# A change to a kernel

A Trainium2 kernel in raw Bass. Each change is traced through the code before it is run; then its result is given, and at the end why.

## The inputs

The reference program's inputs, by name, type and shape:

~~~text
x: float32 [3125, 128]
src: int32 [100000]
dst: int32 [100000]
edge_attr_64: float32 [100000, 64]
edge_type_16: int32 [100000]
L0_gnn_We1: float32 [320, 32]
L0_gnn_be1: float32 [32]
L0_gnn_We2: float32 [32, 128]
L0_gnn_be2: float32 [128]
L0_gnn_Wn1: float32 [256, 64]
L0_gnn_bn1: float32 [64]
L0_gnn_Wn2: float32 [64, 128]
L0_gnn_bn2: float32 [128]
L1_gnn_W: float32 [128, 128]
L1_gnn_a_src: float32 [4, 32]
L1_gnn_a_tgt: float32 [4, 32]
L2_gnn_W: float32 [128, 128]
L2_gnn_a_left: float32 [16, 8]
L2_gnn_a_right: float32 [16, 8]
L2_gnn_bias: float32 [128]
L3_gnn_bases: float32 [8, 128, 128]
L3_gnn_coefficients: float32 [16, 8]
L3_gnn_w_self: float32 [128, 128]
~~~

## The kernel

This version passes the check below. Parts that the changes do not touch are left out, as marked.

~~~python
import math
from contextlib import ExitStack
from itertools import chain
import concourse.bass as bass
from concourse import mybir
ALU = mybir.AluOpType
ACT = mybir.ActivationFunctionType
AX = mybir.AxisListType
F32 = mybir.dt.float32
I32 = mybir.dt.int32
BF16 = mybir.dt.bfloat16
SP, DVE, ACTE, PEE = mybir.EngineType.SP, mybir.EngineType.DVE, mybir.EngineType.Activation, mybir.EngineType.PE
F16 = mybir.dt.float16
P = 128
N_NODES = 3125
N_BINS = -(-N_NODES // P)
N_ROWS = N_BINS * P
FULL = N_NODES // P
LAST = N_NODES - FULL * P
D = 128
# ... lines 21 to 23 left out
TILES = 4
BLOCK = TILES * P
HALF_TILES = TILES // 2
HALF = HALF_TILES * P
UNROLL = 16
GROUP = 8
WIDE = 2 * GROUP
N_FULL = -(-N_EDGES // HALF)
N_MAIN = -(-N_EDGES // BLOCK)
N_EXTRA = N_BINS - 1
N_BLOCKS = N_MAIN + N_EXTRA // 2
N_HALVES = 2 * N_BLOCKS
EXTRA = 2 * N_MAIN
# ... lines 37 to 39 left out
N_REL, N_BASES = 16, 8
HID1, HID2 = 32, 64
IN_D = EDGE_D + HID1
EPS = 1e-5
BIG = 1e30
DW = 4
WORDS = 1024
N_TILES = N_BLOCKS * TILES
KEY_BIT, INDEX_BIT = 18, 2
# ... lines 49 to 52 left out
MIXED = IN_TURN = list(range(N_BLOCKS))
def real_halves(o):
    return [h for h in range(2) if o >= N_MAIN or 2 * o + h < N_FULL]
def real_tiles(o):
    return [t for t in range(TILES) if t // HALF_TILES in real_halves(o) and (o < N_MAIN or t % HALF_TILES == 0)]
def half_width(o):
    return P if o >= N_MAIN else HALF
# ... lines 60 to 67 stand in the diff
        for lag, fn in stages:
            if 0 <= k - lag < N_BLOCKS:
                fn(k - lag, (k - lag) // UNROLL, (k - lag) % UNROLL)
        if k >= first:
            next(extra, None)
    for _ in extra:
        pass
def pipeline(eng, stages, unroll=UNROLL):
    deepest = max(lag for lag, _ in stages)
    for step in range(N_BLOCKS + deepest):
        for lag, fn in stages:
            k = step - lag
            if 0 <= k < N_BLOCKS:
                fn(k, k // unroll, k % unroll)
class Shared:
    pass
class Chain:
    def __init__(self, eng, sem):
        self.eng, self.sem, self.n = eng, sem, 0
    def do(self, ins):
        self.n += 1
        ins.then_inc(self.sem, 1)
        self.eng.wait_ge(self.sem, self.n)
class Core:
# ... lines 92 to 100 left out
    def sb(self, name, shape, dt=F32):
        return self.ctx.enter_context(self.nc.sbuf_tensor(f"{self.tag}_{name}", shape, dt))
    def ps(self, name, shape=(P, 512)):
        return self.ctx.enter_context(self.nc.psum_tensor(f"{self.tag}_ps_{name}", list(shape), F32))
    def sem(self, name):
        self.taken.append(self.nc.alloc_semaphore(name=f"{self.tag}_s_{name}"))
        return self.taken[-1]
    def sems(self, name, n):
        return [self.sem(f"{name}{i}") for i in range(n)]
    def block(self):
        return self.ctx.enter_context(self.nc.Block())
def constants(nc, g):
    with Core(nc, "con") as c:
        s_c = c.sem("c")
# ... lines 115 to 163 left out
def block_tables(v, ch, g, sort, turn, bins_i, bins_f, starts):
# ... lines 165 to 173 left out
    yield v.sem_inc(s_row, 1)
# ... lines 175 to 196 left out
def source_words(v, g, s_ord, s_res, s_src):
# ... lines 198 to 207 left out
        ins = v.tensor_single_scalar(p_i[:, bit:bit + 1], p_i[:, 0:1], bit, ALU.logical_shift_right)
# ... lines 209 to 221 left out
    for _ in range(SRC_AT - 4):
        yield
    v.wait_ge(s_src, 48)
    src_i, dst_i, type_i, mixed = g.source
# ... lines 226 to 261 left out
def relation_weights(v, g, s_in, s_wall):
    v.wait_ge(s_in, 32)
    per_base = g.coef[:].rearrange("p (r b) -> p r b", b=N_BASES)
    wide, n = [D, 4, D], 0
# ... lines 266 to 278 left out
def sort_rows(v, ch, here, there, width):
    size = 2
    while size <= width:
# ... lines 282 to 286 left out
        here, there = there, here
        step = half // 2
        while step:
# ... lines 290 to 292 left out
            here, there = there, here
# ... lines 294 to 307 left out
def ordered_rows(v, g, s_ord, n):
    here, there = g.words_in[:].bitcast(F32), g.words[:].bitcast(F32)
    size = 2
    while size <= WORDS:
        step = size // 2
        while step:
# ... lines 314 to 316 left out
            here, there, step = there, here, step // 2
# ... lines 318 to 324 left out
    here, there = g.words[:].bitcast(F32), g.words_in[:].bitcast(F32)
    scratch = g.H[:].rearrange("p a f -> p (a f)")
    other, turned = scratch[:, 0:WORDS], scratch[:, WORDS:2 * WORDS]
# ... lines 328 to 348 left out
        here, there = there, here
# ... lines 350 to 357 left out
    here, there = g.words, g.words_in
# ... lines 359 to 375 left out
SORT_K = N_MAIN // 2
# ... lines 377 to 387 left out
        ins = v.scalar_tensor_tensor(sort.pick[:, a % PICKS, :], sort.rank[:], sort.base[0:SORT_P, a:a + 1],
                                     sort.in_bin[0], ALU.add, ALU.mult)
# ... lines 390 to 403 left out
    parts = [(g.rec_d[:, 2 * first:2 * n, :].rearrange("p (k t) w -> p k (t w)", t=HALF_TILES),
              dram[first * HALF:n * HALF, :].rearrange("(k p t) w -> p k (t w)", p=P, t=HALF_TILES))]
# ... lines 406 to 425 left out
        spare = c.sb("spare", [SORT_K, 12 * BLOCK + 1], I32)[:]
        mixed, tidy = (spare[:, n * BLOCK * DW:(n + 1) * BLOCK * DW].rearrange("p (e w) -> p e w", w=DW) for n in range(2))
# ... lines 428 to 439 left out
        ht, stage = c.sb("ht", [D, N_ROWS]), c.sb("stage", [P, N_BINS, HID1])
# ... lines 441 to 681 left out
THREE = [range(a, min(a + 3, N_BINS)) for a in range(0, N_BINS, 3)]
def span(bins):
    return slice(bins[0], bins[-1] + 1)
class Norm:
# ... lines 686 to 689 left out
        self.s_own, self.s_fin, self.s_var, self.s_std, self.s_rstd, self.s_h, self.s_shares = (
            c.sem(n) for n in "own fin var std rstd h shares".split())
    def begin(self, v):
        g = self.g
        self.ch = Chain(v, self.s_own)
# ... lines 695 to 704 left out
        g, ch, here = self.g, self.ch, span(THREE[n])
# ... lines 706 to 722 left out
    def add_shares(self, gp):
        for n, bins in enumerate(THREE):
            there = self.g.X[:, span(bins), :]
# ... lines 726 to 736 left out
        here = span(THREE[n])
        act.activation(self.g.std[:, here], self.mv[:, here, 1], ACT.Sqrt, bias=self.eps[:]).then_inc(self.s_std, 1)
    def scales(self, v, n):
        here = span(THREE[n])
# ... lines 741 to 758 left out
        mm = pe.transpose(p_t[n % len(p_t)][:, i * P:(i + 1) * P], g.H[:, a, :], g.ident[:])
# ... lines 760 to 764 left out
def attention_nodes(nc, g, layer, tables):
    heads = 4 if layer == 1 else 8
    f, wide = D // heads, D + 2 * heads
    with Core(nc, f"n{layer}") as c:
        norm = Norm(nc, c, g, layer)
        ht, w = c.sb("ht", [D, N_ROWS]), c.sb("w", [D, wide])
        prod = c.sb("prod", [D, 2, heads, f])
        whole = c.sb("stage", [P, N_BINS, tables.shape[-1]])
        stage = whole[:, :, 0:heads * (f + 1)].rearrange("p a (h f) -> p a h f", h=heads)
        p_t, p_m, p_w = [c.ps(f"t{i}") for i in range(2)], [c.ps(f"m{i}") for i in range(2)], c.ps("w")
        s_t, s_tc, s_w, s_wc, s_m, s_mc, s_row, s_one, s_prod = (
            c.sem(n) for n in "t tc w wc m mc row one prod".split())
        block = c.block()
        @block.vector
        def _(v):
# ... lines 780 to 783 left out
            rows = g.a1 if layer == 1 else g.a2
            order = "p s (h f) -> p s h f" if layer == 1 else "p s (f h) -> p s h f"
# ... lines 786 to 790 left out
            v.tensor_reduce(w[:, D:wide].rearrange("p (s h) -> p s h", s=2), prod[:], AX.X, ALU.add).then_inc(s_wc, 1)
# ... lines 792 to 799 left out
        def _(act):
            for n in range(len(THREE) + 3):
# ... lines 802 to 807 left out
                if 0 <= n - 3:
                    m, here = n - 3, span(THREE[n - 3])
                    act.wait_ge(s_m, m + 1)
                    made = p_m[m % 2][:, 0:len(THREE[m]) * wide].rearrange("p (a w) -> p a w", w=wide)
# ... lines 812 to 814 left out
                    act.copy(g.tgt[:, here, 0:heads], made[:, :, D + heads:wide]).then_inc(s_mc, 1)
        @block.tensor
        def _(pe):
            if layer == 2:
                pe.transpose(p_w[:, 0:D], g.w2[:], g.ident[:]).then_inc(s_w, 1)
# ... lines 820 to 834 left out
        def _(gp):
            if layer == 1:
                gp.memset(stage[:, :, :, f], 1.0).then_inc(s_one, 1)
            norm.clear(gp)
        @block.sync
        def _(sp):
            if layer == 1:
                sp.wait_ge(s_one, 1)
            rows = tables.rearrange("(a n) f -> n a f", a=N_BINS)
            for n in range(2, len(THREE), 3):
                here = slice(THREE[n - 2][0], THREE[n][-1] + 1)
                sp.wait_ge(s_mc, n + 1)
                sp.dma_start(rows[:, here, :], whole[:, here, :]).then_inc(s_row, 16)
# ... lines 848 to 850 left out
def ge(eng, sem, value):
    if isinstance(value, int) and value <= 0:
        return
    eng.wait_ge(sem, value)
AT_ONCE = 4
def halves_of(nc, engine, table, order, most):
    held = {}
    def read(halves):
        return nc.values_load_multi_w_load_instructions(
            table[0:1, halves], [engine], min_val=0, max_val=most,
            skip_runtime_bounds_check_because="the table is clipped to this range where it is made")[1]
    def two(k):
        o = order[k]
# ... lines 864 to 871 stand in the diff
    def two(o):
        e = 2 * (o - N_MAIN)
        return enumerate(nc.values_load_multi_w_load_instructions(
            table[0:1, e:e + 2], [engine], min_val=0, max_val=N_EDGES - P,
            skip_runtime_bounds_check_because="the table is clipped to this range where it is made")[1])
    return two
def tick(eng, sem):
    eng.sem_inc(sem, 1)
def gather_stage(gp, offsets, row, table, s_free, s_g, order, ready=None):
    def gather(k, q, b):
        ge(gp, s_free, k - (UNROLL - 1))
        if ready:
            ready(k)
        for t in real_tiles(order[k]):
            gp.indirect_dma_start(row[b][:, t, :], None, table,
                                  bass.IndirectOffsetOnAxis(offsets(order[k], t), axis=0)).then_inc(s_g[b], 16)
    return gather
def source_of(g, word=0):
    return lambda o, t: g.rec_d[:, o * TILES + t, word:word + 1]
def last_halves(v, ch, g, c):
    ends, odd = g.ends, g.odd[:]
    own, more, at = c.sb("own", [P, N_BINS]), c.sb("more", [P, N_EXTRA]), c.sb("at", [P, N_EXTRA])
# ... lines 894 to 902 left out
def edge_mlp(nc, g, args, edge_attr, edges_dram, rec_d_dram):
    with Core(nc, "mlp") as c:
        hot = [c.sb(f"hot{b}", [P, TILES, P]) for b in range(RING)]
        row = [c.sb(f"row{b}", [P, TILES, IN_D]) for b in range(UNROLL)]
# ... lines 907 to 918 left out
        s_g, s_tick = c.sems("g", UNROLL), c.sem("tick")
        (s_init, s_hot, s_turn, s_turned, s_dst, s_h1, s_h1r, s_em, s_emr, s_h2, s_h2r, s_nm, s_nmr,
         s_sum, s_acc) = (c.sem(n) for n in
                          "init hot turn turned dst h1 h1r em emr h2 h2r nm nmr sum acc".split())
        s_e, s_r, s_aim = c.sems("e", UNROLL), c.sems("r", LAPS), c.sems("aim", UNROLL)
        s_x = c.sems("x", N_BLOCKS - N_MAIN)
        s_loc, s_hot_t, s_q, s_neg, s_ord, s_res, s_src = (
            c.sem(n) for n in "loc hot_t q neg ord res src".split())
# ... lines 927 to 941 left out
        def _(gp):
            gp.sem_inc(s_init, 1)
# ... lines 944 to 956 left out
        def _(sp):
            unsorted = sp.value_load(g.unsorted[0:1, 0:1], min_val=0, max_val=1)
            starts = starts_of(nc, SP, g.start)
            def load_records(k, dram):
# ... lines 961 to 965 left out
                if 2 <= k < 2 + N_BLOCKS - N_MAIN:
                    extra = N_MAIN + k - 2
                    for h, start in starts(extra):
                        at = (2 * extra + h) * HALF_TILES
# ... lines 970 to 972 left out
            def load_run(k, q, b):
# ... lines 974 to 982 left out
                else:
                    for h in real_halves(o):
                        at, tiles = (2 * o + h) * HALF, slice(h * HALF_TILES, (h + 1) * HALF_TILES)
# ... lines 986 to 1012 left out
        def _(act):
            def turned(k, q, b):
                act.wait_ge(s_turn, k + 1)
                ge(act, s_h1, k - 1)
                wide = half_width(MIXED[k])
                act.copy(by_half(row_t[b % 2])[:, :, 0:wide], by_half(p_row)[0:IN_D, :, 0:wide]).then_inc(s_turned, 1)
            def h1_relu(k, q, b):
                act.wait_ge(s_h1, k + 1)
                ge(act, s_em, k - 1)
                wide = half_width(MIXED[k])
                act.activation(h1[b % 2][:, 0:wide], p_h1[0:2 * HID1, 0:wide], ACT.Relu).then_inc(s_h1r, 1)
            def em_relu(k, q, b):
                act.wait_ge(s_em, k + 1)
                ge(act, s_h2, k - 1)
                wide = half_width(MIXED[k])
                act.activation(by_half(em[b % 2])[:, :, 0:wide], p_em[:, :, 0:wide], ACT.Relu,
                               bias=g.be2[:]).then_inc(s_emr, 1)
            def h2_relu(k, q, b):
                act.wait_ge(s_h2, k + 1)
                ge(act, s_nm, k - 1)
                wide = half_width(MIXED[k])
# ... lines 1034 to 1036 left out
        def _(pe):
# ... lines 1038 to 1046 left out
            def sides(k):
                wide = half_width(MIXED[k])
                return [(n, slice(n * HALF, n * HALF + wide), p_h2[n * HID2:(n + 1) * HID2, 0:wide]) for n in range(2)]
            def firsts(k):
                wide = half_width(MIXED[k])
# ... lines 1052 to 1087 left out
            def mm_nm(k, q, b):
# ... lines 1089 to 1091 left out
                for t in range(2):
                    for n in range(2):
                        if n * HALF_TILES + t not in real_tiles(MIXED[k]):
                            continue
                        rows = slice(n * HID2, (n + 1) * HID2)
# ... lines 1097 to 1099 left out
            def mm_sum(k, q, b):
# ... lines 1101 to 1107 left out
                mm.then_inc(s_sum, 1)
            pipeline(pe, [(1, turn), (3, mm_h2), (2, mm_h1), (4, mm_sum), (2, mm_em), (3, mm_nm), (2, mm_q)])
        @block.vector
        def _(v):
# ... lines 1112 to 1115 left out
            v.sem_inc(s_init, 1)
            last_halves(v, ch, g, c)
            v.wait_ge(s_init, 2)
            def localize(k, q, b):
                o = MIXED[k]
                records(v)(k)
                target = g.rec_d[:, o * TILES:(o + 1) * TILES, 1].bitcast(F32).rearrange("p (h t) -> p h t", h=2)
                shift = g.shift[:, 2 * o:2 * o + 2].unsqueeze(2).broadcast_to([P, 2, HALF_TILES])
                v.tensor_tensor(target, target, shift, ALU.add).then_inc(s_loc, 1)
# ... lines 1125 to 1156 left out
RING = 4
# ... lines 1158 to 1166 left out
def bring_aims(sp, dst, starts, aim, o, s_aim):
    if o >= N_MAIN:
        for h, start in starts(o):
            sp.dma_start(aim[:, h * HALF:h * HALF + P], dst[bass.ds(start, P)].partition_broadcast(P)).then_inc(s_aim, 16)
    else:
        n = min(BLOCK, N_EDGES - o * BLOCK)
        sp.dma_start(aim[:, 0:n], dst[o * BLOCK:o * BLOCK + n].partition_broadcast(P)).then_inc(s_aim, 32)
def add_sum(nc, v, g, bin_of, p_sum, width, ring, s_sum, s_acc, s_tick):
    bins = halves_of(nc, DVE, bin_of, MIXED, N_BINS - 1)
    def fn(k, q, b):
        bank = p_sum if ring == 1 else p_sum[b % ring]
        tick(v, s_tick)
        both = bins(k)
        v.wait_ge(s_sum, k + 1)
        for h, a in both:
            ge(v, s_acc, 2 * k + h)
            there = g.acc[:, bass.ds(a, 1), 0:width]
            v.tensor_tensor(there, there, half_sum(bank, h, width).unsqueeze(1), ALU.add).then_inc(s_acc, 3 - len(both) if h == 0 else 1)
    return fn
WORD_RUNS = [(n, min(n + 32, EXTRA)) for n in range(0, EXTRA, 32)]
DECODED_FIRST, DECODE_EVERY = 3, 12
def word_run(g, n):
# ... lines 1189 to 1219 stand in the diff
        for b in range(N_BASES):
            ch.do(v.tensor_tensor(prod, one, per_base[:, b].unsqueeze(1).broadcast_to(wide), ALU.mult))
            ch.do(v.tensor_reduce(g.mixes[:, here, b], prod, AX.X, ALU.add))
def relation(nc, g, args, tables, out):
    with Core(nc, "rel") as c:
        norm = Norm(nc, c, g, 3)
        ht = g.rec_d[:].rearrange("p a w -> p (a w)").bitcast(F32)[:, 0:N_ROWS]
        ring, banks = 3, 4
        stage = c.sb("stage", [P, ring, N_REL * D])
        sort = Shared()
        sort.blocks_i = c.sb("blocks_i", [P, N_BINS], I32)
        sort.blocks, sort.upto, sort.step = (c.sb(n, [P, N_BINS]) for n in ("blocks", "upto", "step"))
        sort.past, sort.cols = c.sb("past", [N_BINS, EXTRA]), c.sb("cols", [N_BINS, 1])
        sort.odd, sort.start_f = c.sb("odd", [P, N_EXTRA]), c.sb("start_f", [P, N_EXTRA])
# ... lines 1234 to 1246 stand in the diff
                 for o in range(EARLY)]
        fours = [range(a, min(a + 4, N_BINS)) for a in range(0, N_BINS, 4)]
        p_acc, p_x = c.ps("acc", (P, len(fours) * 4 * D)), c.ps("x")
        bank = [p_acc[:, n * 512:(n + 1) * 512] for n in range(len(fours))]
        p_m, p_t, sort.p_total, sort.p_pos = bank[0:banks], bank[4:5], bank[5], bank[6]
# ... lines 1252 to 1258 stand in the diff
        runs = list(range(len(WORD_RUNS)))
        order = runs[:5] + [len(runs)] + runs[5:]
        def decoded(o):
            return order.index(len(runs) if o >= N_MAIN else 2 * o // 32) + 1
        @block.sync
        def _(sp):
            def words(n):
                sp.dma_start(*word_run(g, n)).then_inc(s_word[n], 16)
            words(0)
            by_node = g.tabh.rearrange("(a n) f -> n a f", a=N_BINS)
            by_bin = tables.rearrange("(a n r) f -> a n (r f)", a=N_BINS, n=P)
            for a in range(N_BINS):
                if a in (1, 2, 4):
                    n = (1, 2, 4).index(a)
                    here = slice(THREE[3 * n][0], THREE[3 * n + 2][-1] + 1)
                    sp.wait_ge(norm.s_h, 3 * n + 3)
                    sp.dma_start(by_node[:, here, :], g.H[:, here, :]).then_inc(s_row, 16)
                ge(sp, s_mc, copies(True, a, 3))
                sp.wait_ge(s_ma, copies(False, a, 3))
                sp.dma_start(by_bin[a], stage[:, a % ring, :]).then_inc(s_out[a % ring], 16)
                if a in (20, 22):
# ... lines 1280 to 1287 stand in the diff
                if bins[0] < last:
                    sp.dma_start(out[bins[0] * P:last * P, :].rearrange("(a b) f -> b a f", b=P),
                                 g.X[:, bins[0]:last, :]).then_inc(s_o, 16)
            sp.dma_start(out[FULL * P:N_NODES, :], g.X[0:LAST, FULL, :]).then_inc(s_o, 16)
            sp.wait_ge(s_o, 16 * len(fours))
            sp.wait_ge(s_row, 48)
        @block.gpsimd
        def _(gp):
            norm.add_shares(gp)
            gp.wait_ge(s_node_i, 1)
            gp.wait_ge(s_row, 48)
# ... lines 1299 to 1304 stand in the diff
                                          bass.IndirectOffsetOnAxis(node_i[:, at:at + 1], axis=0)).then_inc(s_early, 16)
# ... lines 1306 to 1319 stand in the diff
                if n < len(THREE):
                    norm.deviation(act, n)
                if 0 < n <= len(THREE):
                    norm.apply(act, n - 1)
            for n in range(5):
                scaled(n)
                if n == 1:
                    keep_three(act, ht, p_t, 0, s_t, s_tc)
            for a in range(N_BINS):
                if a >= ring:
                    act.wait_ge(s_out[a % ring], 16 * (a // ring))
                for part in range(4):
                    if not by_vector(a, part):
                        act.wait_ge(s_m, banks * a + part + 1)
                        act.copy(stage[:, a % ring, part * 512:(part + 1) * 512], p_m[part]).then_inc(s_ma, 1)
                scaled(2 * a + 5)
                scaled(2 * a + 6)
                if a % 3 == 1 and a // 3 + 1 < len(THREE):
# ... lines 1338 to 1340 left out
            for o in range(N_MAIN, N_BLOCKS):
                for h, start in starts(o):
                    at = (2 * o + h) * HALF_TILES
                    act.dma_start(g.word[:, at:at + 1], g.words_dram[bass.ds(start, P)].rearrange("(p t) -> p t", t=1)
                                  ).then_inc(s_word[-1], 16)
            def measure_gap(k):
                o = ORDER[k]
                ge(act, s_sum, k - (HOTS - 1))
                act.wait_ge(s_loc, decoded(o))
                for t in real_tiles(o):
                    at = o * TILES + t
                    ins = act.activation(hot[k % HOTS][:, t, :], g.iota[:], ACT.Square, scale=-1.0, bias=local[:, at:at + 1])
                ins.then_inc(s_gap, 1)
            def make_hot(k):
                act.wait_ge(s_gap, k + 1)
                there = hot[k % HOTS][:, tile_slice(ORDER[k]), :]
                act.activation(there, there, ACT.Relu, scale=-1.0, bias=1.0).then_inc(s_hot, 1)
# ... lines 1358 to 1363 left out
        def _(pe):
            pe.transpose(p_m[3][:, 0:D], g.w_self[:], g.ident[:]).then_inc(s_w, 1)
# ... lines 1366 to 1368 left out
            def product(a, part):
                if a:
                    vector = by_vector(a - 1, part)
                    pe.wait_ge(s_mc if vector else s_ma, copies(vector, a - 1, part))
                pe.matmul(p_m[part], ht[:, a * P:(a + 1) * P],
                          g.wall[:, 4 * part:4 * part + 4, :].rearrange("i r o -> i (r o)"),
                          start=True, stop=True).then_inc(s_m, 1)
            for a in range(N_BINS):
                pe.wait_ge(s_tc, a // 3 + 1)
                for part in range(4):
                    product(a, part)
                if a % 3 == 1 and a // 3 + 1 < len(THREE):
                    turn_three(pe, g, norm, p_t, a // 3 + 1, s_tc, s_t)
                if a == TURNS_AT:
                    table_turns(pe, g, sort, turn)
                if a == SUMS_AT:
                    table_sums(pe, g, sort, turn)
            pe.wait_ge(s_mc, copies(True, N_BINS - 1, 3))
            pe.wait_ge(s_ma, copies(False, N_BINS - 1, 3))
            pe.wait_ge(s_tabs, 1)
# ... lines 1389 to 1433 stand in the diff
            v.wait_ge(s_w, 1)
            v.tensor_copy(g.w_self[:], p_m[3][:, 0:D]).then_inc(s_wc, 1)
            norm.begin(v)
            norm.residual(v, 0)
            for n in range(len(THREE)):
                if n + 1 < len(THREE):
                    norm.residual(v, n + 1)
                v.wait_ge(norm.s_fin, n + 1)
                norm.scan(v, n)
# ... lines 1443 to 1448 stand in the diff
            later = source_tables(v, ch, g, sort, turn, bins_f, s_cnt)
            for a in range(N_BINS):
                first = True
                for part in range(4):
                    if by_vector(a, part):
                        v.wait_ge(s_m, banks * a + part + 1)
                        if first and a >= ring:
                            v.wait_ge(s_out[a % ring], 16 * (a // ring))
                        first = False
# ... lines 1458 to 1463 stand in the diff
            def decode(i):
                n = order[i]
                if n == len(runs):
                    v.wait_ge(s_word[-1], 16 * N_EXTRA)
                    halves, tiles = slice(EXTRA, N_HALVES), slice(HALF_TILES * EXTRA, HALF_TILES * N_HALVES, HALF_TILES)
                    each = 1
                else:
                    v.wait_ge(s_word[n], 16)
                    halves, each = slice(*WORD_RUNS[n]), HALF_TILES
                    tiles = slice(HALF_TILES * halves.start, HALF_TILES * halves.stop)
                v.tensor_scalar(g.index[:, tiles], g.word[:, tiles], INDEX_BIT, 0xFFFF, ALU.logical_shift_right,
                                ALU.bitwise_and).then_inc(s_ix, 1)
                v.tensor_single_scalar(number[:, tiles], g.word[:, tiles], KEY_BIT, ALU.logical_shift_right).then_inc(s_node, 1)
                v.wait_ge(s_node, i + 1)
                wide = [P, halves.stop - halves.start, each]
                v.tensor_tensor(local[:, tiles].rearrange("p (h t) -> p h t", t=each),
                                number[:, tiles].rearrange("p (h t) -> p h t", t=each),
# ... lines 1481 to 1515 stand in the diff
                v.tensor_tensor(g.X[:, here, :], g.X[:, here, :], p_acc[:, bins[0] * D:(bins[-1] + 1) * D].rearrange(
                    "p (a f) -> p a f", f=D), ALU.add).then_inc(s_sums, 1)
def three_parts(v, ch, parts, rest, x):
    ch.do(v.tensor_copy(parts[:, :, 0, :], x))
    ch.do(v.tensor_tensor(rest, x, parts[:, :, 0, :], ALU.subtract))
    ch.do(v.tensor_copy(parts[:, :, 1, :], rest))
    ch.do(v.tensor_tensor(rest, rest, parts[:, :, 1, :], ALU.subtract))
    ch.do(v.tensor_copy(parts[:, :, 2, :], rest))
def softmax_sum(nc, g, args):
    H, f = 4, D // 4
    W = H * (f + 1)
    ROW = W + H
    LANES = GROUP * H
    cells = [P, GROUP, TILES, H]
    with Core(nc, "gat") as c:
        rows = c.sb("row", [P, WIDE, TILES, ROW])
        aim = [c.sb(f"aim{b}", [P, BLOCK], I32) for b in range(RING)]
        hot_t = [c.sb(f"hot_t{b}", [P, BLOCK], BF16) for b in range(RING)]
# ... lines 1534 to 1536 left out
        parts, rest = c.sb("parts", [P, N_BINS, 3, H], BF16), c.sb("rest", [P, N_BINS, H])
        s_split, s_term, s_twice, s_begun, s_least, s_old = (c.sem(n) for n in "split term twice begun least old".split())
# ... lines 1539 to 1544 left out
        most = g.H[:].rearrange("p a f -> p (a f)")[:, 0:(N_HALVES + 1) * H].rearrange("p (n h) -> p n h", h=H)
# ... lines 1546 to 1554 left out
        s_g, s_aim, s_tick = c.sems("g", WIDE), c.sems("aim", RING), c.sem("tick")
        (s_init, s_hot_t, s_tgt, s_t, s_low, s_fifth, s_e, s_loc, s_lane, s_laned, s_run, s_top, s_back, s_less,
         s_wgt, s_msg, s_hot, s_sum, s_kept, s_most, s_arg, s_fade, s_part, s_scaled, s_mul, s_acc, s_gap, s_shown) = (
            c.sem(n) for n in ("init hot_t tgt t low fifth e loc lane laned run top back less wgt msg hot sum kept "
# ... lines 1559 to 1561 left out
        def side(b):
# ... lines 1563 to 1567 left out
        def at_end(fn):
            def stage(k, q, b):
# ... lines 1570 to 1593 left out
        def _(act):
            act.wait_ge(s_init, 2)
            bins = halves_of(nc, ACTE, g.bin_d, IN_TURN, N_BINS - 1)
            def bring_tgt(k, q, b):
                ge(act, s_t, k - (WIDE - 1))
                tick(act, s_tick)
                if k == 0:
                    act.wait_ge(s_split, 5)
# ... lines 1602 to 1604 left out
            def bring_local(k, n, b, q):
# ... lines 1606 to 1608 left out
                act.copy(local[:, side(b)], here.unsqueeze(3).broadcast_to([P, TILES, GROUP, H])).then_inc(s_loc, 1)
            def fifth_exp(k, n, b, q):
                act.wait_ge(s_low, n + 1)
                act.activation(low[:, side(b)], low[:, side(b)], ACT.Exp, bias=fifth[:]).then_inc(s_fifth, 1)
# ... lines 1613 to 1634 left out
            def keep_sum(k, q, b):
                act.wait_ge(s_sum, k + 1)
                ge(act, s_acc, 2 * (k - (WIDE - 1)))
                at = b % GROUP * 2
# ... lines 1639 to 1657 left out
        def _(pe):
            pe.wait_ge(s_init, 2)
            def take(k, q, b):
# ... lines 1661 to 1664 left out
                for t in range(TILES):
                    at = (t * GROUP + b % GROUP) * 3 * H
# ... lines 1667 to 1680 left out
            def back(k, n, b, q):
                ge(pe, s_wgt, n)
                pe.wait_ge(s_top, n + 1)
                for side_at, lane_from in enumerate((lane_top, lane_mark)):
                    for t in range(TILES):
                        at = (side_at * TILES + t) * LANES
# ... lines 1687 to 1700 left out
        def _(v):
# ... lines 1702 to 1755 left out
            def message(k, q, b):
                v.wait_ge(s_wgt, 2 * q + side(b) + 1)
                part = rows[:, b, :, 0:W].rearrange("p t (h f) -> p t h f", h=H)
# ... lines 1759 to 1765 left out
            def fades(k, n, b, q):
# ... lines 1767 to 1769 left out
                first = 2 * GROUP * n
                here = slice(first, first + 2 * GROUP)
                main = min(max(EXTRA - first, 0), 2 * GROUP)
# ... lines 1773 to 1825 left out
        here = g.X[:, span(bins), :]
        yield v.tensor_tensor(here, here, g.bias2[:].unsqueeze(1).broadcast_to([P, len(bins), D]), ALU.add)
def attention_sum(nc, g, args):
    heads, f = 8, D // 8
    W, T = heads * (f + 1), heads
    with Core(nc, "att") as c:
        hot = [c.sb(f"hot{b}", [P, TILES, P]) for b in range(UNROLL)]
        row = [c.sb(f"row{b}", [P, TILES, heads, f + 1]) for b in range(UNROLL)]
# ... lines 1834 to 1841 left out
        s_g, s_tick = c.sems("g", UNROLL), c.sem("tick")
        (s_hot, s_turn, s_turned, s_tgt, s_t, s_read, s_val, s_wgt, s_msg, s_sum, s_acc) = (
            c.sem(n) for n in "hot turn turned tgt t read val wgt msg sum acc".split())
        s_mrg, s_out, s_swap, s_iota, s_in, s_wall = (c.sem(n) for n in "mrg out swap iota in wall".split())
        g.bases, g.coef = c.sb("bases", [D, N_BASES, D]), c.sb("coef", [P, N_REL * N_BASES])
        g.part = c.sb("part", [D, 4, D])
# ... lines 1848 to 1934 left out
        def sb(name, shape, dt=F32):
            return ctx.enter_context(nc.sbuf_tensor(name, shape, dt))
        def dram(name, shape, dt=F32):
            return nc.dram_tensor(name, shape, dt).ap()
        g.ident, g.ones, g.earlier = sb("ident", [P, P]), sb("ones", [P, P]), sb("earlier", [P, P])
        g.iota, g.iota_blocks = sb("iota", [P, P]), sb("iota_blocks", [P, N_HALVES])
        g.rec_d = sb("rec_d", [P, HALF_TILES * N_HALVES, DW], I32)
        g.bin_d, g.bin_s = sb("bin_d", [1, N_HALVES], I32), sb("bin_s", [1, N_HALVES], I32)
        rec_d_dram = dram("rec_d_dram", [N_POS, DW], I32)
        g.words_dram = dram("words_dram", [P * WORDS], I32)
        g.words = sb("words", [P, WORDS], I32)
        g.words_in = sb("words_in", [P, WORDS], I32)
        g.word, g.index = g.words[:, 0:HALF_TILES * N_HALVES], g.words_in[:, 0:HALF_TILES * N_HALVES]
        g.sign, g.less_sign, g.turn_sign = sb("sign", [P, LEVELS + 1]), sb("less_sign", [P, LEVELS + 1]), sb("turn_sign", [P, LEVELS])
        g.start_s, g.shift_s = sb("start_s", [1, N_EXTRA], I32), sb("shift_s", [P, N_HALVES])
        g.iota_p, g.node, g.keep = sb("iota_p", [P, 1]), sb("node", [P, N_HALVES]), sb("keep", [P, N_HALVES])
# ... lines 1951 to 1953 left out
        g.seen, g.last = sb("seen", [P, N_EXTRA]), sb("last", [1, N_EXTRA], I32)
# ... lines 1955 to 1965 left out
        g.H, g.TMP = sb("H", [P, N_BINS, D]), sb("TMP", [P, N_BINS, D])
# ... lines 1967 to 1987 left out
def kernel(**inputs):
# ... lines 1989 to 1994 left out
    for short, name in _INS.items():
        a = _np.ascontiguousarray(inputs[name])
        arrays[f"in_{name}"] = a
        args[short] = nc.dram_tensor(f"in_{name}", a.shape, _mybir.dt.from_np(a.dtype), kind="ExternalInput").ap()
# ... lines 1999 to 2002 left out
~~~

## The check

Each version is built for the chip and then run in the instruction-level simulator with its race detector on. The run must end, and the outputs must be finite and agree with the reference within bounds. A version can fail by a data race, a semaphore race, a deadlock, NaN or inf, wrong values, a read of memory that it has not written, or a refusal by the build. The simulator fills memory that was never written with NaN and refuses most reads of bytes that still belong to an earlier tile.

## Change 1, to the kernel above

~~~diff
--- before.py
+++ after.py
@@ -60,8 +60,8 @@
 def tile_slice(o):
     tiles = real_tiles(o)
     return slice(0, tiles[-1] + 1, HALF_TILES if o >= N_MAIN else 1)
-def landed(order, k):
-    return 16 * sum(len(real_tiles(order[i])) for i in range(k % UNROLL, k + 1, UNROLL))
+def landed(order, k, ring=UNROLL):
+    return 16 * sum(len(real_tiles(order[i])) for i in range(k % ring, k + 1, ring))
 def unrolled(stages, extra, first):
     deepest = max(lag for lag, _ in stages)
     for k in range(N_BLOCKS + deepest):
@@ -864,8 +864,8 @@
         if o >= N_MAIN:
             return list(enumerate(read(slice(2 * o, 2 * o + 2))))
         at = o % AT_ONCE * 2
-        if at == 0:
-            held["main"] = read(slice(2 * o, 2 * (o + AT_ONCE)))
+        if held.get("of") != o // AT_ONCE:
+            held["of"], held["main"] = o // AT_ONCE, read(slice(2 * o - at, 2 * o - at + 2 * AT_ONCE))
         return [(h, held["main"][at + h]) for h in real_halves(o)]
     return two
 def starts_of(nc, engine, table):
@@ -1189,31 +1189,45 @@
     first, last = WORD_RUNS[n]
     return (g.word[:, HALF_TILES * first:HALF_TILES * last].rearrange("p (k t) -> p k t", t=HALF_TILES),
             g.words_dram[first * HALF:last * HALF].rearrange("(k p t) -> p k t", p=P, t=HALF_TILES))
-EARLY = 16
-CHUNKS = 9
-CHUNKS_AT, TAKEN_AT, SUMMED_AT = 2, 6, 16
-FOR_NORM = 4
+EARLY, OWN = 16, 10
+CHUNKS, TRIPLES = 8, 3
+UNITS, BEGIN_AT, SUM_LAG = 2, 2, 5
+FOR_NORM, PARTS_AT = 4, 14
 TURNS_AT, SUMS_AT = 12, 15
-HOTS = 8
+HOTS, OWN_HOTS, ROWS, MIDDLE = 6, 14, 10, N_NODES // 2
+def made_blocks():
+    every = (EARLY - 3) / OWN
+    own = {3 + int(n * every): [] for n in range(OWN)}
+    for n in range(OWN):
+        own[3 + int(n * every)].append(EARLY + n)
+    return [o for e in range(EARLY) for o in own.get(e, []) + [e]]
+MADE = made_blocks()
+def units_of(o):
+    return CHUNKS + (1 if o < EARLY else -(-N_BINS // TRIPLES))
 def source_order():
-    at = {SUMMED_AT + CHUNKS * e: e for e in range(EARLY)}
-    rest = iter(range(EARLY, N_BLOCKS))
+    at, units, last = {}, 0, 0
+    for o in MADE:
+        units += units_of(o)
+        last = max(last + 1, BEGIN_AT + -(-units // UNITS) + SUM_LAG)
+        at[last] = o
+    rest = iter(REST)
     return [at[k] if k in at else next(rest) for k in range(N_BLOCKS)]
-ORDER, REST = source_order(), list(range(EARLY, N_BLOCKS))
+REST = list(range(EARLY + OWN, N_BLOCKS))
+ORDER = source_order()
 def by_vector(a, part):
     return a >= FOR_NORM and part % 2 == 1
 def copies(vector, a, part):
     return sum(by_vector(*divmod(n, 4)) == vector for n in range(4 * a + part + 1))
 def early_coefs(v, ch, g, one, prod, kind_i, kind, coef, s_in):
-    word, most = g.word[:, 0:EARLY * TILES], EARLY * TILES // 2
+    word, most = g.word[:, 0:len(MADE) * TILES], len(MADE) * TILES // 4
     wide = [P, most, N_REL]
-    one, prod = (x.rearrange("p (t r) -> p t r", r=N_REL) for x in (one, prod))
+    one, prod = (x[:, 0:most * N_REL].rearrange("p (t r) -> p t r", r=N_REL) for x in (one, prod))
     per_base = coef[:].rearrange("p (r b) -> p b r", b=N_BASES)
     ch.do(v.tensor_scalar(kind_i[:], word, INDEX_BIT, N_REL - 1, ALU.logical_shift_right, ALU.bitwise_and))
     ch.do(v.tensor_copy(kind[:], kind_i[:]))
     ch.do(v.tensor_single_scalar(kind[:], kind[:], 1.0, ALU.add))
     v.wait_ge(s_in, 32)
-    for n in range(2):
+    for n in range(4):
         here = slice(n * most, (n + 1) * most)
         ch.do(v.tensor_tensor(one, g.iota[:, 0:N_REL].unsqueeze(1).broadcast_to(wide),
                               kind[:, here].unsqueeze(2).broadcast_to(wide), ALU.is_equal))
@@ -1234,13 +1248,19 @@
         bins_f = c.sb("bins_f", [P, N_HALVES])
         hot = [c.sb(f"hot{b}", [P, TILES, P]) for b in range(HOTS)]
         number, local = c.sb("number", [P, HALF_TILES * N_HALVES], I32), c.sb("local", [P, HALF_TILES * N_HALVES])
-        rows = c.sb("row", [P, UNROLL, TILES, D])
-        row = [rows[:, b] for b in range(UNROLL)]
+        rows = c.sb("row", [P, ROWS, TILES, D])
+        row = [rows[:, b] for b in range(ROWS)]
+        parts, columns = c.sb("parts", [P, N_BINS, 3, D], BF16), c.sb("columns", [P, N_BINS])
+        target = c.sb("target", [P, 2, BLOCK], F16)
+        spare = stage[:].rearrange("p n f -> p (n f)")
+        own_words = [spare[:, n * BLOCK:(n + 1) * BLOCK].bitcast(I32) for n in range(2)]
+        own_rows = [spare[:, n * BLOCK:(n + 1) * BLOCK].rearrange("p (t f) -> p t f", t=TILES) for n in range(2, 4)]
+        own_hots = [spare[:, 4 * BLOCK:].bitcast(BF16)[:, n * BLOCK:(n + 1) * BLOCK] for n in range(OWN_HOTS)]
         bases, coef = c.sb("bases", [D, N_BASES, D]), c.sb("coef", [P, N_REL * N_BASES])
         turned = c.sb("turned", [D, 2, BLOCK])
-        kind_i, kind = c.sb("kind_i", [P, EARLY * TILES], I32), c.sb("kind", [P, EARLY * TILES])
+        kind_i, kind = c.sb("kind_i", [P, len(MADE) * TILES], I32), c.sb("kind", [P, len(MADE) * TILES])
         node_i = c.sb("node_i", [P, EARLY * TILES], I32)
-        g.mixes = c.sb("mixes", [P, EARLY * TILES, N_BASES])
+        g.mixes = c.sb("mixes", [P, len(MADE) * TILES, N_BASES])
         homes = [home[:].rearrange("p a f -> p (a f)") for home in (g.TMP, g.acc, g.H)]
         each = N_ROWS // BLOCK
         early = [homes[o // each][:, o % each * BLOCK:(o % each + 1) * BLOCK].rearrange("p (t f) -> p t f", t=TILES)
@@ -1252,7 +1272,9 @@
         s_v, s_t, s_tc, s_w, s_wc, s_m, s_mc, s_ma, s_cnt, s_in, s_row, s_node_i, s_early, s_tabs = (
             c.sem(n) for n in "v t tc w wc m mc ma cnt in row node_i early tabs".split())
         s_out, turn = c.sems("out", ring), c.sems("turn", 4)
-        s_g, s_word = c.sems("g", UNROLL), c.sems("word", len(WORD_RUNS) + 1)
+        s_g, s_word = c.sems("g", ROWS), c.sems("word", len(WORD_RUNS) + 1)
+        s_filled, s_parts, s_split, s_own_word, s_decoded, s_picks, s_took = (
+            c.sem(n) for n in "filled parts split own_word decoded picks took".split())
         s_ix, s_gap, s_hot, s_sum, s_node, s_loc, s_sums, s_o, s_chunk, s_turned, s_part, s_mix = (
             c.sem(n) for n in "ix gap hot sum node loc sums o chunk turned part mix".split())
         block = c.block()
@@ -1280,8 +1302,20 @@
                     words((20, 22).index(a) + 1)
             sp.dma_start(coef[:], args["coefficients"].rearrange("r b -> (r b)").partition_broadcast(P)).then_inc(s_in, 16)
             sp.dma_start(bases[:], args["bases"].rearrange("b i o -> i b o")).then_inc(s_in, 16)
-            for n in runs[3:]:
+            for n in runs[3:5]:
                 words(n)
+            for n in range(ring):
+                sp.wait_ge(s_out[n], 16 * len(range(n, N_BINS, ring)))
+            def bring_words(n):
+                ge(sp, s_decoded, n - 1)
+                first = (EARLY + n) * BLOCK
+                sp.dma_start(own_words[n % 2], g.words_dram[first:first + BLOCK].partition_broadcast(P)).then_inc(s_own_word, 16)
+            bring_words(0)
+            bring_words(1)
+            for n in runs[5:]:
+                words(n)
+            for n in range(2, OWN):
+                bring_words(n)
             for n, bins in enumerate(fours):
                 last = min(bins[-1] + 1, FULL)
                 sp.wait_ge(s_sums, n + 1)
@@ -1299,6 +1333,7 @@
             for o in range(EARLY):
                 if o == 2 * each:
                     gp.wait_ge(s_t, len(THREE))
+                    gp.wait_ge(s_parts, len(THREE))
                 for t in range(TILES):
                     at = o * TILES + t
                     gp.indirect_dma_start(early[o][:, t, :], None, g.tabh,
@@ -1306,14 +1341,14 @@
             for n in range(ring):
                 gp.wait_ge(s_out[n], 16 * len(range(n, N_BINS, ring)))
             for r, o in enumerate(REST):
-                if r >= UNROLL:
-                    gp.wait_ge(s_sum, ORDER.index(REST[r - UNROLL]) + 1)
+                if r >= ROWS:
+                    gp.wait_ge(s_sum, ORDER.index(REST[r - ROWS]) + 1)
                 gp.wait_ge(s_ix, decoded(o))
                 for t in real_tiles(o):
                     at = o * TILES + t
-                    gp.indirect_dma_start(row[r % UNROLL][:, t, :], None, tables,
+                    gp.indirect_dma_start(row[r % ROWS][:, t, :], None, tables,
                                           bass.IndirectOffsetOnAxis(g.index[:, at:at + 1], axis=0)
-                                          ).then_inc(s_g[r % UNROLL], 16)
+                                          ).then_inc(s_g[r % ROWS], 16)
         @block.scalar
         def _(act):
             def scaled(n):
@@ -1389,45 +1424,60 @@
             for a in range(N_BINS):
                 pe.matmul(p_acc[:, a * D:(a + 1) * D], ht[:, a * P:(a + 1) * P], g.w_self[:],
                           start=(a % 4 == 0), stop=True, skip_group_check=True)
-            rest_bins, early_bins = (halves_of(nc, PEE, g.bin_s, ORDER, N_BINS - 1) for _ in range(2))
+            rest_bins, early_bins, own_bins = (halves_of(nc, PEE, g.bin_s, ORDER, N_BINS - 1) for _ in range(3))
             def mm_sum(k):
                 o = ORDER[k]
-                both = (early_bins if o < EARLY else rest_bins)(k)
+                both = (early_bins if o < EARLY else own_bins if o in MADE else rest_bins)(k)
                 pe.wait_ge(s_hot, k + 1)
-                if o < EARLY:
-                    pe.wait_ge(s_part, (CHUNKS - 1) * (o + 1))
-                    here = early[o]
+                if o in MADE:
+                    pe.wait_ge(s_part, CHUNKS * (MADE.index(o) + 1))
+                    here = early[o] if o < EARLY else own_rows[o % 2]
                 else:
-                    r = o - EARLY
-                    pe.wait_ge(s_g[r % UNROLL], landed(REST, r))
-                    here = row[r % UNROLL]
+                    r = o - REST[0]
+                    pe.wait_ge(s_g[r % ROWS], landed(REST, r, ROWS))
+                    here = row[r % ROWS]
                 for h, a in both:
                     for t in real_tiles(o):
                         if t // HALF_TILES == h:
                             mm = pe.matmul(p_acc[:, bass.ds(a * D, D)], hot[k % HOTS][:, t, :], here[:, t, :],
                                            start=False, stop=True, skip_group_check=True)
                 mm.then_inc(s_sum, 1)
-            def chunk(n):
-                e, i = divmod(n, CHUNKS)
-                if i == 0:
-                    pe.wait_ge(s_early, 16 * TILES * (e + 1))
-                    ge(pe, s_part, (CHUNKS - 1) * e)
-                    for t in range(TILES):
-                        mm = pe.transpose(p_x[:, t * P:(t + 1) * P], early[e][:, t, :], g.ident[:])
-                else:
-                    t, side = divmod(i - 1, 2)
-                    pe.wait_ge(s_turned, e + 1)
-                    ge(pe, s_part, (CHUNKS - 1) * e + i - 1)
-                    mm = pe.matmul(p_x[:], turned[:, e % 2, t * P:(t + 1) * P],
-                                   bases[:, 4 * side:4 * side + 4, :].rearrange("i b o -> i (b o)"), start=True, stop=True)
-                mm.then_inc(s_chunk, 1)
+            def made():
+                for j, o in enumerate(MADE):
+                    ge(pe, s_part, CHUNKS * j)
+                    if o < EARLY:
+                        pe.wait_ge(s_early, 16 * TILES * (o + 1))
+                        for t in range(TILES):
+                            mm = pe.transpose(p_x[:, t * P:(t + 1) * P], early[o][:, t, :], g.ident[:])
+                        mm.then_inc(s_filled, 1)
+                        yield
+                    else:
+                        for a in range(N_BINS):
+                            n = (o - EARLY) * N_BINS + a
+                            pe.wait_ge(s_picks, n + 1)
+                            for part in range(3):
+                                mm = pe.matmul(p_x[:], parts[:, a, part, :], own_hots[n % OWN_HOTS],
+                                               start=(a == 0 and part == 0), stop=(a == N_BINS - 1 and part == 2))
+                            mm.then_inc(s_took, 1)
+                            if a % TRIPLES == TRIPLES - 1 or a == N_BINS - 1:
+                                yield
+                    pe.wait_ge(s_turned, j + 1)
+                    for i in range(CHUNKS):
+                        t, side = divmod(i, 2)
+                        ge(pe, s_part, CHUNKS * j + i)
+                        pe.matmul(p_x[:], turned[:, j % 2, t * P:(t + 1) * P],
+                                  bases[:, 4 * side:4 * side + 4, :].rearrange("i b o -> i (b o)"),
+                                  start=True, stop=True).then_inc(s_chunk, 1)
+                        yield
+            units = made()
             for k in range(N_BLOCKS):
                 mm_sum(k)
-                if k == CHUNKS_AT:
+                if k == BEGIN_AT:
                     pe.wait_ge(s_in, 32)
                     pe.wait_ge(s_mix, 1)
-                if 0 <= k - CHUNKS_AT < CHUNKS * EARLY:
-                    chunk(k - CHUNKS_AT)
+                if k >= BEGIN_AT:
+                    for _ in range(UNITS):
+                        next(units, None)
         @block.vector
         def _(v):
             ch = Chain(v, s_v)
@@ -1443,6 +1493,8 @@
                 if n:
                     norm.scales(v, n - 1)
             norm.scales(v, len(THREE) - 1)
+            ch.do(v.tensor_scalar(columns[:], g.iota_blocks[:, 0:N_BINS], float(P), -float(MIDDLE), ALU.mult, ALU.add))
+            ch.do(v.tensor_scalar(columns[:], columns[:], g.iota_p[:], None, ALU.add))
             v.wait_ge(s_word[0], 16)
             v.tensor_scalar(node_i[:], g.word[:, 0:EARLY * TILES], INDEX_BIT + 4, 0xFFF, ALU.logical_shift_right,
                             ALU.bitwise_and).then_inc(s_node_i, 1)
@@ -1458,6 +1510,12 @@
                         v.tensor_copy(stage[:, a % ring, part * 512:(part + 1) * 512], p_m[part]).then_inc(s_mc, 1)
                         if a >= len(THREE) - 1:
                             next(later, None)
+                if 0 <= a - PARTS_AT < len(THREE):
+                    n = a - PARTS_AT
+                    here, wide = span(THREE[n]), len(THREE[n])
+                    v.wait_ge(norm.s_h, n + 1)
+                    three_parts(v, ch, parts[:, here], turned[:, 0, 0:wide * D].rearrange("p (a f) -> p a f", f=D), g.H[:, here, :])
+                    v.sem_inc(s_parts, 1)
             for _ in later:
                 pass
             v.sem_inc(s_tabs, 1)
@@ -1481,35 +1539,66 @@
                                 g.shift_s[:, halves].unsqueeze(2).broadcast_to(wide), ALU.add).then_inc(s_loc, 1)
             mixed = Chain(v, s_mix)
             mixed.n = 1
-            def mix(n):
-                e, i = divmod(n, CHUNKS)
-                v.wait_ge(s_chunk, n + 1)
-                if i == 0:
-                    v.tensor_copy(turned[:, e % 2, :], p_x[:]).then_inc(s_turned, 1)
-                    return
-                t, side = divmod(i - 1, 2)
-                there = early[e][:, t, :]
-                for j in range(4):
-                    b = 4 * side + j
-                    share, part = g.mixes[:, e * TILES + t, b:b + 1], p_x[:, j * D:(j + 1) * D]
-                    if b == 0:
-                        ins = v.tensor_scalar(there, part, share, None, ALU.mult)
-                    else:
-                        ins = v.scalar_tensor_tensor(there, part, share, there, ALU.mult, ALU.add)
-                    if j < 3:
-                        mixed.do(ins)
-                ins.then_inc(s_part, 1)
-                v.wait_ge(s_part, (CHUNKS - 1) * e + i)
+            def own_hot(n):
+                v.wait_ge(s_own_word, 16 * (n + 1))
+                word, there = own_words[n % 2], target[:, n % 2, :]
+                v.tensor_scalar(word, word, INDEX_BIT + 4, 0xFFF, ALU.logical_shift_right, ALU.bitwise_and).then_inc(s_split, 1)
+                v.wait_ge(s_split, n + 1)
+                v.tensor_single_scalar(there.rearrange("n (h t p) -> n h t p", h=2, t=HALF_TILES),
+                                       word.rearrange("n (h p t) -> n h t p", h=2, t=HALF_TILES),
+                                       -float(MIDDLE), ALU.add).then_inc(s_decoded, 1)
+                v.wait_ge(s_decoded, n + 1)
+                for a in range(N_BINS):
+                    at = n * N_BINS + a
+                    ge(v, s_took, at - OWN_HOTS + 1)
+                    v.tensor_scalar(own_hots[at % OWN_HOTS], there, columns[:, a:a + 1], None, ALU.is_equal).then_inc(s_picks, 1)
+                    if a % 5 == 4:
+                        yield
+            def mix(j, o):
+                if o < EARLY:
+                    v.wait_ge(s_filled, j + 1 - sum(x >= EARLY for x in MADE[:j]))
+                    rows_of = early[o]
+                else:
+                    v.wait_ge(s_took, (o - EARLY + 1) * N_BINS)
+                    rows_of = own_rows[o % 2]
+                    if o >= EARLY + 2:
+                        v.wait_ge(s_sum, ORDER.index(o - 2) + 1)
+                v.tensor_copy(turned[:, j % 2, :], p_x[:]).then_inc(s_turned, 1)
+                for i in range(CHUNKS):
+                    yield
+                    t, side = divmod(i, 2)
+                    v.wait_ge(s_chunk, CHUNKS * j + i + 1)
+                    there = rows_of[:, t, :]
+                    for x in range(4):
+                        b = 4 * side + x
+                        share, part = g.mixes[:, o * TILES + t, b:b + 1], p_x[:, x * D:(x + 1) * D]
+                        if b == 0:
+                            ins = v.tensor_scalar(there, part, share, None, ALU.mult)
+                        else:
+                            ins = v.scalar_tensor_tensor(there, part, share, there, ALU.mult, ALU.add)
+                        if x < 3:
+                            mixed.do(ins)
+                    ins.then_inc(s_part, 1)
+                    v.wait_ge(s_part, CHUNKS * j + i + 1)
+            def made():
+                for j, o in enumerate(MADE):
+                    if o >= EARLY:
+                        yield from own_hot(o - EARLY)
+                    yield from mix(j, o)
             for i in range(DECODED_FIRST):
                 decode(i)
             early_coefs(v, ch, g, p_x[:], turned[:, 0, :], kind_i, kind, coef, s_in)
             v.sem_inc(s_mix, 1)
+            units = made()
             for k in range(N_BLOCKS):
                 i = DECODED_FIRST + k // DECODE_EVERY
                 if k % DECODE_EVERY == 0 and i < len(order):
                     decode(i)
-                if 0 <= k - TAKEN_AT < CHUNKS * EARLY:
-                    mix(k - TAKEN_AT)
+                if k >= BEGIN_AT + SUM_LAG:
+                    for _ in range(UNITS):
+                        next(units, None)
+            for _ in units:
+                pass
             v.wait_ge(s_sum, N_BLOCKS)
             for bins in fours:
                 here = span(bins)
~~~

### Trace

1. The hunks in diff order.
 - `landed` gains `ring`.
 - `halves_of` keys its cached read on `o // AT_ONCE`.
 - The constants change: OWN=10 blocks 16..25 are made without a gather, HOTS goes 8 to 6, ROWS is 10, and `MADE`, `units_of`, `source_order` and `REST` are new or rewritten.
 - `early_coefs` covers 104 tiles in four passes.
 - Buffers: `parts`, `columns` and `target` are new. `own_words`, `own_rows` and `own_hots` alias `stage`.
 - Seven semaphores are added and s_g shrinks to 10.
 - Sync brings broadcast words. Pool waits on `s_parts`, and its gathers use ROWS.
 - PE runs a `made()` generator through p_x. Vector builds columns, parts, one-hots and mixes.

2. `MADE`: every = 1.3, so the own keys are 3,4,5,6,8,9,10,12,13,14. The list is 0,1,2,16,3,17,4,18,5,19,6,7,20,8,21,9,22,10,11,23,12,24,13,25,14,15, which is 26 entries. Units are 9 for an early block and 8+9=17 for an own block, 314 in all. PE's generator yields 1+8, and 9+8 (a=2,5,...,23, then 24), so the counts agree. Block 0 is summed at 2+5+5=12 and block 16 at 2+22+5=29. The last made block is at 2+157+5=164. N_EDGES is left out. The old order already placed a block at 151, and index 164 needs N_BLOCKS above 164. The 1024-word row allows up to 256, so nothing printed contradicts it.

3. `halves_of`: REST starts at 26, and 26 % 4 = 2, so the old `at == 0` test would not have read. The new code reads from 2*26-4=48 to 56, and `held["main"][at + h]` with at=4 gives entry 52. That is correct. A third reader `own_bins` handles 16..25 without disturbing the other two. It holds eight more PE register values; the Trainium skill does not give a register limit.

4. Aliases of `stage`: `spare` has 6144 words. Words take 0..1023, own rows 1024..2047, and hots start at 2048. The remaining 4096 fp32 words are 8192 bf16, of which 14*512=7168 are used. Sync waits for all of `s_out` before `bring_words(0)`, and vector first touches the aliases after `s_own_word`, so the old stage reads are finished.

5. Space: parts 19200, columns 100, target 2048, kinds +320, mixes +1280, against rows -12288 and hots -4096. Growth is 6564 bytes. The total cannot be formed from the printed lines.

6. `early_coefs`: most=26, and 26*16=416 fits p_x and half of `turned`. Tiles 64..103 lie in word run 1, and `decode(0..2)` runs first and waits s_word[0], [1] and [2] (given the order of runs). PE touches p_x only after `s_mix` reaches 1. One PSUM input appears per instruction.

7. Node selection: `columns` = 128a+p-1562 (the fills of `iota_blocks` and `iota_p` are left out). Target = node-1562 stays within ±2048 for real nodes, which fp16 holds exactly. DRAM order inside a half is (p t); target is written as (h t p) from `(h p t) -> h t p`, matching the tile order of `mixes`. Three bf16 parts rebuild fp32 closely. The stationary operand is [nodes, D] and the moving operand [nodes, 512], so p_x comes out [D, edges], the same form as the transposes.

8. Parts: vector writes them at a=14..22 after `norm.s_h`, each step through `ch.do`, then increments `s_parts`. Pool overwrites H from o=12 (each=6, third home) only after `s_parts` reaches 9. This closes.

9. PSUM p_x: the fill of j waits `s_part` 8j. Chunk 0 waits `s_turned` j+1, and chunk i waits 8j+i. Vector waits `s_filled` or `s_took` 25(n+1) before its copy. For the first own block (j=3) PE waits s_part 24, starts at a=0 part 0, and stops at a=24 part 2. The intervening `mm_sum` writes go to p_acc, a different tensor. No collision.

10. Rings: hot `at` waits took at-13, which covers user at-14. own_rows for 18 waits for the sum of 16, at index 29; PE reaches block 18's first chunk at unit 88, step 46, after mm_sum(29). REST rows: r=10 waits for the sum of REST[0], and `landed(REST, 10, 10)` sums r=0 and 10. These agree.

11. Is there a deadlock through decode? Vector does 8 units per early and 13 per own block, 258 in all, so before the decode at k=12m it needs PE to about step 14.6m-7. At m=3 that is step 37, using rest blocks up to about 58, while blocks below 80 are decoded. At m=10 it is about 139, using rest blocks to about 143, below 192. No cycle.

12. Word brings. Sync:
 `ge(sp, s_decoded, n - 1)` then `sp.dma_start(own_words[n % 2], ...).then_inc(s_own_word, 16)`.
 For n=0 and n=1 the bound is ≤0, so both issue back to back with no wait. Vector waits `v.wait_ge(s_own_word, 16 * (n + 1))`, which is 16 for n=0. Can only DMA 0 supply those 16? Each DMA's increments come from up to 16 engines finishing independently. The Trainium skill's DMA page says that two DMAs in flight sharing one semaphore let such a wait pass early, and that completion is not FIFO per issuing engine. So some of the 16 can come from DMA 1 while `own_words[0]` is incomplete.

13. Does a later trip restore order? n=2 issues once `s_decoded` is 1, which says nothing of DMA 1. Vector's wait for 32 can then be met by DMAs 0 and 2 while DMA 1 is open. A middle trip, n=5, repeats it with DMA 6 in flight. Only the last wait, 160, requires all increments.

14. Is this shape already in the printed code? `s_early` is shared with intermediate waits, but by Pool-issued gathers. Sync-issued transfers awaited singly use one semaphore each (`s_word[n]`) or one per slot (`s_out[a % ring]`, `s_aim[b]`); `s_row`, `s_in` and `s_o` are awaited here only at their full totals. `s_own_word` breaks that pattern. The Pool case shows that a checker may still take a queue as ordered, so detection is not certain.

15. Weighing: layout, rings, PSUM and progress close. The fault standing is `s_own_word`, two Sync DMAs in flight under one counter with a partial wait, first met at own block 16. The forecast is a semaphore race, with a pass possible if the detector orders DMAs of one queue.

Verdict before the run: it fails with a semaphore race (chance of passing: 42 in 100).

### Result

The version failed with a semaphore race.

~~~text
SemaphoreRace: DVE (I-97262) waits for semaphore $155 rel_s_own_word >= 16, which can be met by SP (I-85308) (incremented it to 16) and also by SP (I-85309) (incremented it to 32): on hardware the wait may pass after either.
~~~

## Trying a fix

Step 12 found this fault. I-97262 is the DVE wait for `s_own_word >= 16`; I-85308 and I-85309 are likely the SP transfers of `bring_words(0)` and `bring_words(1)`, which share $155. Each `own_words` slot needs its own counter, since only one transfer per slot is ever open.

~~~diff
--- before.py
+++ after.py
@@ -1274,6 +1274,7 @@
         s_out, turn = c.sems("out", ring), c.sems("turn", 4)
         s_g, s_word = c.sems("g", ROWS), c.sems("word", len(WORD_RUNS) + 1)
-        s_filled, s_parts, s_split, s_own_word, s_decoded, s_picks, s_took = (
-            c.sem(n) for n in "filled parts split own_word decoded picks took".split())
+        s_own_word = c.sems("own_word", 2)
+        s_filled, s_parts, s_split, s_decoded, s_picks, s_took = (
+            c.sem(n) for n in "filled parts split decoded picks took".split())
         s_ix, s_gap, s_hot, s_sum, s_node, s_loc, s_sums, s_o, s_chunk, s_turned, s_part, s_mix = (
             c.sem(n) for n in "ix gap hot sum node loc sums o chunk turned part mix".split())
@@ -1310,5 +1311,5 @@
                 ge(sp, s_decoded, n - 1)
                 first = (EARLY + n) * BLOCK
-                sp.dma_start(own_words[n % 2], g.words_dram[first:first + BLOCK].partition_broadcast(P)).then_inc(s_own_word, 16)
+                sp.dma_start(own_words[n % 2], g.words_dram[first:first + BLOCK].partition_broadcast(P)).then_inc(s_own_word[n % 2], 16)
             bring_words(0)
             bring_words(1)
@@ -1541,5 +1542,5 @@
             mixed.n = 1
             def own_hot(n):
-                v.wait_ge(s_own_word, 16 * (n + 1))
+                v.wait_ge(s_own_word[n % 2], 16 * (n // 2 + 1))
                 word, there = own_words[n % 2], target[:, n % 2, :]
                 v.tensor_scalar(word, word, INDEX_BIT + 4, 0xFFF, ALU.logical_shift_right, ALU.bitwise_and).then_inc(s_split, 1)
~~~

Transfer n issues after `s_decoded` reaches n-1, so vector has already waited for transfer n-2 of the same slot. Each wait for 16 * (n // 2 + 1) then needs every increment issued on its semaphore; both slots end at 80. One more semaphore is taken and no buffer space. The race stopped the run at the first own block, so a later fault in values or ordering may still be hidden, but the other rings and counts close. Chance of passing: 80 in 100.

The patched version passed the check.

The pass confirms that one counter per slot removes the reported race and that the rest of the change holds in the check; the patched version was not run on a chip. It cures the fault, and both first transfers may still be in flight together. The older `s_early` looks alike only in that partial totals are awaited on one semaphore, there of Pool-issued gathers. The check accepts it.

## Why change 1 failed

For a wait for at least a count, an increment that it did not count is safe when ordered after the wait or after the increments that it counted; by the message, the second transfer's is neither. Before the change these loads did not exist, and each words run had its own `s_word[n]`.

A chip could be harmed (not run): the Trainium skill's DMA page reports stale partitions from this pattern, and here stale words would select wrong nodes.

The trace in hindsight. The forecast was right. Step 12 decided it, and step 13 carries it correctly to later trips: the wait for 32 can be met by DMAs 0 and 2, and only the last wait, 160, needs all ten DMAs.

Step 14's doubt, whether the checker orders one queue's DMAs, is settled by the message for these Sync transfers. The patched version passed, which settles for the simulator the progress, space and values that steps 2 to 11 left open. Step 2 rested on the unprinted N_EDGES, step 5 on a total that cannot be formed, and step 7 on left-out fills of `iota_blocks` and `iota_p`.

To carry over. When several DMAs add to one semaphore and a wait counts only some of them, check that each uncounted DMA that the waiting engine does not already know complete is issued after that wait has passed or after all the counted increments have arrived.
